# A change to a kernel

A Trainium2 kernel in Tile for eight cores. Each change is traced through the code before it is run; then its result is given, and at the end why.

## The reference

~~~python
import numpy as np
import jax
import jax.numpy as jnp
def _softmax(x, axis=-1):
    return jax.nn.softmax(x, axis=axis)
def _gelu(x):
    return jax.nn.gelu(x, approximate=True)
def _silu(x):
    return jax.nn.silu(x)
def _sigmoid(x):
    return jax.nn.sigmoid(x)
def _layernorm(x, axis=-1, eps=1e-05):
    m = jnp.mean(x, axis=axis, keepdims=True)
    v = jnp.var(x, axis=axis, keepdims=True)
    return (x - m) / jnp.sqrt(v + eps)
def _scatter_add(tgt, idx, src, axis=0):
    return tgt.at[idx].add(src)
def _segment_sum(src, seg, n):
    return jax.ops.segment_sum(src, seg, n)
kernel_name = 'mk_seq_postln_d1_jaxref_r4_2083a7'
def setup_float32(seed: int=0):
    np.random.seed(seed)
    _w = jnp.asarray
    def _L0_attn_setup():
        import jax, jax.numpy as jnp
        import numpy as np
        H = 256
        NH = 16
        HD = H // NH
        B, S = (2, 512)
        key = jax.random.key(0)
        ks = jax.random.split(key, 6)
        std = 0.02
        x = jax.random.normal(ks[0], (B, S, H), dtype=jnp.float32)
        w_qkv = jax.random.normal(ks[1], (3 * H, H), dtype=jnp.float32) * std
        b_qkv = jnp.zeros((3 * H,), dtype=jnp.float32)
        ln_g = jnp.ones((H,), dtype=jnp.float32)
        ln_b = jnp.zeros((H,), dtype=jnp.float32)
        w_ent = jax.random.normal(ks[2], (1, H), dtype=jnp.float32) * std
        b_ent = jnp.zeros((1,), dtype=jnp.float32)
        w_out = jax.random.normal(ks[3], (H, H), dtype=jnp.float32) * std
        b_out = jnp.zeros((H,), dtype=jnp.float32)
        return {'x': x, 'ln_g': ln_g, 'ln_b': ln_b, 'w_qkv': w_qkv, 'b_qkv': b_qkv, 'w_ent': w_ent, 'b_ent': b_ent, 'w_out': w_out, 'b_out': b_out}
    _L0_attn_in = _L0_attn_setup()
    def _L0_ffn_setup():
        import jax, jax.numpy as jnp
        import numpy as np
        BLOCK = 16
        _GRID = jnp.array([0.0, 0.5, 1.0, 1.5, 2.0, 3.0, 4.0, 6.0], dtype=jnp.float32)
        _MID = jnp.array([0.25, 0.75, 1.25, 1.75, 2.5, 3.5, 5.0], dtype=jnp.float32)
        def fp4_quant_dequant(x):
            shape = x.shape
            xb = x.reshape(shape[:-1] + (shape[-1] // BLOCK, BLOCK))
            scale = jnp.max(jnp.abs(xb), axis=-1, keepdims=True) / 6.0
            scale = jnp.maximum(scale, jnp.float32(1e-12))
            xn = xb / scale
            idx = jnp.searchsorted(_MID, jnp.abs(xn))
            q = _GRID[idx] * jnp.sign(xn) * scale
            return q.reshape(shape)
        def fp4_linear(x, w):
            xq = fp4_quant_dequant(x)
            wq = fp4_quant_dequant(w)
            return jnp.einsum('bsk,nk->bsn', xq, wq)
        key = jax.random.key(0)
        k1, k2, k3, k4 = jax.random.split(key, 4)
        H, I = (256, 704)
        x = jax.random.normal(k1, (4, 1024, H), dtype=jnp.float32)
        w_gate = jax.random.normal(k2, (I, H), dtype=jnp.float32) * 0.02
        w_up = jax.random.normal(k3, (I, H), dtype=jnp.float32) * 0.02
        w_down = jax.random.normal(k4, (H, I), dtype=jnp.float32) * 0.02
        return {'x': x, 'w_gate': w_gate, 'w_up': w_up, 'w_down': w_down}
    _L0_ffn_in = _L0_ffn_setup()
    _d = {'L0_attn_x': _L0_attn_in['x'], 'L0_attn_ln_g': _L0_attn_in['ln_g'], 'L0_attn_ln_b': _L0_attn_in['ln_b'], 'L0_attn_w_qkv': _L0_attn_in['w_qkv'], 'L0_attn_b_qkv': _L0_attn_in['b_qkv'], 'L0_attn_w_ent': _L0_attn_in['w_ent'], 'L0_attn_b_ent': _L0_attn_in['b_ent'], 'L0_attn_w_out': _L0_attn_in['w_out'], 'L0_attn_b_out': _L0_attn_in['b_out'], 'L0_ffn_w_gate': _L0_ffn_in['w_gate'], 'L0_ffn_w_up': _L0_ffn_in['w_up'], 'L0_ffn_w_down': _L0_ffn_in['w_down']}
    _x0 = _d['L0_attn_x']
    _d['L0_attn_x'] = jax.random.normal(jax.random.fold_in(jax.random.key(0), 1), (8, 1024, 256), dtype=_x0.dtype)
    del _x0
    return _d
def reference_float32(L0_attn_x, L0_attn_ln_g, L0_attn_ln_b, L0_attn_w_qkv, L0_attn_b_qkv, L0_attn_w_ent, L0_attn_b_ent, L0_attn_w_out, L0_attn_b_out, L0_ffn_w_gate, L0_ffn_w_up, L0_ffn_w_down):
    def _L0_attn_ref(x, ln_g, ln_b, w_qkv, b_qkv, w_ent, b_ent, w_out, b_out):
        import jax, jax.numpy as jnp
        import numpy as np
        H = 256
        NH = 16
        HD = H // NH
        B, S = (2, 512)
        b, s, h = x.shape
        scale = 1.0 / jnp.sqrt(jnp.float32(HD))
        TEMP = 0.1
        mu = jnp.mean(x, axis=-1, keepdims=True)
        var = jnp.mean(jnp.square(x - mu), axis=-1, keepdims=True)
        xn = (x - mu) / jnp.sqrt(var + 1e-06) * ln_g + ln_b
        qkv = xn @ w_qkv.T + b_qkv
        qkv = qkv.reshape(b, s, 3, NH, HD).transpose(2, 0, 3, 1, 4)
        q, k, v = (qkv[0], qkv[1], qkv[2])
        scores = jnp.einsum('bhqd,bhkd->bhqk', q, k) * scale
        causal = jnp.tril(jnp.ones((s, s), dtype=bool))
        scores = jnp.where(causal[None, None], scores, -jnp.inf)
        probs = jax.nn.softmax(scores / TEMP, axis=-1)
        gate = jax.nn.sigmoid(xn @ w_ent.T + b_ent)
        gate = jnp.clip(gate, 0.1, 2.0)[:, None, None, :, 0]
        probs = probs * gate
        out = jnp.einsum('bhqk,bhkd->bhqd', probs, v)
        out = out.transpose(0, 2, 1, 3).reshape(b, s, h)
        return (out @ w_out.T + b_out) * 0.1
    def _L0_ffn_ref(x, w_gate, w_up, w_down):
        import jax, jax.numpy as jnp
        import numpy as np
        BLOCK = 16
        _GRID = jnp.array([0.0, 0.5, 1.0, 1.5, 2.0, 3.0, 4.0, 6.0], dtype=jnp.float32)
        _MID = jnp.array([0.25, 0.75, 1.25, 1.75, 2.5, 3.5, 5.0], dtype=jnp.float32)
        def fp4_quant_dequant(x):
            shape = x.shape
            xb = x.reshape(shape[:-1] + (shape[-1] // BLOCK, BLOCK))
            scale = jnp.max(jnp.abs(xb), axis=-1, keepdims=True) / 6.0
            scale = jnp.maximum(scale, jnp.float32(1e-12))
            xn = xb / scale
            idx = jnp.searchsorted(_MID, jnp.abs(xn))
            q = _GRID[idx] * jnp.sign(xn) * scale
            return q.reshape(shape)
        def fp4_linear(x, w):
            xq = fp4_quant_dequant(x)
            wq = fp4_quant_dequant(w)
            return jnp.einsum('bsk,nk->bsn', xq, wq)
        gate = fp4_linear(x, w_gate)
        y = fp4_linear(x, w_up)
        h = jax.nn.silu(gate) * y
        return fp4_linear(h, w_down)
    x = L0_attn_x
    x = _layernorm(x + _L0_attn_ref(x, L0_attn_ln_g, L0_attn_ln_b, L0_attn_w_qkv, L0_attn_b_qkv, L0_attn_w_ent, L0_attn_b_ent, L0_attn_w_out, L0_attn_b_out), axis=-1)
    x = _layernorm(x + _L0_ffn_ref(x, L0_ffn_w_gate, L0_ffn_w_up, L0_ffn_w_down), axis=-1)
    return x
_drawn_inputs = setup_float32
def setup_float32(seed=0):
    import zlib
    import numpy as np
    out = dict(_drawn_inputs(seed))
    spreads = {'L0_attn_ln_g': (1.0, 0.6),
     'L0_attn_ln_b': (0.0, 0.8),
     'L0_attn_b_qkv': (0.0, 0.8),
     'L0_attn_b_out': (0.0, 0.792)}
    factors = {'L0_attn_w_qkv': 8.0, 'L0_attn_w_ent': 8.0, 'L0_attn_w_out': 8.0}
    for name, (base, spread) in spreads.items():
        noise = np.random.default_rng([zlib.crc32(name.encode()), seed]).standard_normal(out[name].shape)
        drawn = base * np.exp(spread * noise) if base else spread * noise
        out[name] = jnp.asarray(drawn.astype(out[name].dtype))
    for name, factor in factors.items():
        out[name] = (out[name] * factor).astype(out[name].dtype)
    return out
def setup_inputs():
    return {k: jnp.asarray(v).astype(jnp.bfloat16) for k, v in setup_float32(0).items()}
def reference(**inputs):
    out = reference_float32(**{k: v.astype(jnp.float32) for k, v in inputs.items()})
    return jax.tree.map(lambda v: v.astype(jnp.bfloat16), out)
~~~

## The kernel

This version passes the check below.

~~~python
import contextlib
import concourse.bass as bass
import concourse.tile as tile
from concourse import mybir
A = mybir.AluOpType
AF = mybir.ActivationFunctionType
X = mybir.AxisListType.X
F32 = mybir.dt.float32
F16 = mybir.dt.float16
BF = mybir.dt.bfloat16
U16 = mybir.dt.uint16
PSUM = bass.MemoryType.PSUM
P = 128
NT = 8
H = 256
NH = 16
I = 704
IS = I // 8
G = 4
WSLOT = 4 * IS + 6 * 32
SC = 16384.0
RND = 1.5 * 2.0**32
PB = {"s2": 3, "pv": 1}
def input_shard_spec():
    eight = ("core_a", "core_b", "hbm")
    return {
        "L0_attn_x": (eight, None, None),
        "L0_ffn_w_gate": (eight, None),
        "L0_ffn_w_up": (eight, None),
        "L0_ffn_w_down": (eight, None),
    }
def kernel(tc, ins, outs):
    nc = tc.nc
    V, S, T, Q, D = nc.vector, nc.scalar, nc.tensor, nc.gpsimd, nc.sync
    out = outs[0]
    x_d = ins["L0_attn_x"][0]
    wqkv_d = ins["L0_attn_w_qkv"]
    bqkv_d = ins["L0_attn_b_qkv"]
    world = [list(range(8))]
    with contextlib.ExitStack() as es:
        const = es.enter_context(tc.tile_pool(name="const", bufs=1))
        work = es.enter_context(tc.tile_pool(name="work", bufs=4))
        pw = es.enter_context(tc.tile_pool(name="pw", bufs=20))
        ps = es.enter_context(tc.tile_pool(name="ps", bufs=2, space=PSUM))
        def mm(dtype=F32, tag="s2"):
            if dtype == F32:
                return ps.tile([P, 512], F32, name=tag + "f", tag=tag, bufs=PB[tag])
            return ps.tile([P, 1024], dtype, name=tag + "h", tag=tag, bufs=PB[tag])
        def big():
            return ps.tile([P, 2, 512], F32, name="s1", tag="s1", bufs=2)
        warm = const.tile([P, 512], BF, name="warm")
        V.memset(warm[:], 0.0)
        def dummy(n):
            for _ in range(n):
                pt = mm(tag="s2")
                T.matmul(pt[:], warm[:, 0:128], warm[:], start=True, stop=True, skip_group_check=True)
        dummy(14)
        x_sb = const.tile([P, NT, H], BF, name="x_sb")
        xv = x_d.rearrange("(t p) h -> p t h", p=P)
        wq_sb = const.tile([P, 6, H], BF, name="wq_sb")
        wqv = wqkv_d.rearrange("(t p) h -> p t h", p=P)
        wo_sb = const.tile([P, 2, H], BF, name="wo_sb")
        wraw = const.tile([IS, 2, H], BF, name="wraw")
        draw = const.tile([P, 192], BF, name="draw")
        D.dma_start(out=x_sb[:, 0:2, :], in_=xv[:, 0:2, :])
        S.dma_start(out=wq_sb[:, 0:4, :], in_=wqv[:, 0:4, :])
        D.dma_start(out=x_sb[:, 2:4, :], in_=xv[:, 2:4, :])
        S.dma_start(out=x_sb[:, 4:8, :], in_=xv[:, 4:8, :])
        def colvec(name, src):
            b = const.tile([P, 2], BF, name=name + "_b")
            D.dma_start(out=b[:], in_=src.rearrange("(t p) -> p t", p=P))
            f = const.tile([P, 2], F32, name=name + "_f")
            S.copy(f[:], b[:])
            return f
        g_sb = colvec("lng", ins["L0_attn_ln_g"][:])
        b_sb = colvec("lnb", ins["L0_attn_ln_b"][:])
        bqk_b = const.tile([P, 2, G], BF, name="bqk_b")
        V.memset(bqk_b[:], 0.0)
        for r in range(4):
            for s in range(2):
                src = bqkv_d[256 * s : 256 * s + 256].rearrange("(g r d) -> r d g", g=G, r=4)[r]
                D.dma_start(out=bqk_b[32 * r : 32 * r + 16, s, :], in_=src)
        went = const.tile([P, 2], BF, name="went")
        D.dma_start(out=went[:], in_=ins["L0_attn_w_ent"][0].rearrange("(t p) -> p t", p=P))
        bent = const.tile([1, 1], BF, name="bent")
        D.dma_start(out=bent[:], in_=ins["L0_attn_b_ent"][:].unsqueeze(0))
        bv = const.tile([1, H], BF, name="bv")
        D.dma_start(out=bv[:], in_=bqkv_d[512:768].unsqueeze(0))
        bo = const.tile([1, H], BF, name="bo")
        D.dma_start(out=bo[:], in_=ins["L0_attn_b_out"][:].unsqueeze(0))
        S.dma_start(out=wq_sb[:, 4:6, :], in_=wqv[:, 4:6, :])
        S.dma_start(out=wo_sb[:], in_=ins["L0_attn_w_out"].rearrange("(t p) h -> p t h", p=P))
        for s, nm in enumerate(("L0_ffn_w_gate", "L0_ffn_w_up")):
            D.dma_start(out=wraw[:, s, :], in_=ins[nm][:, :])
        V.memset(draw[96:P, 128:192], 0.0)
        for c in range(4):
            n = min(192, I - 192 * c)
            D.dma_start(out=draw[32 * c : 32 * c + 32, 0:n], in_=ins["L0_ffn_w_down"][:, 192 * c : 192 * c + n])
        ident_h = const.tile([P, P], F16, name="ident_h")
        ident_b = const.tile([P, P], BF, name="ident_b")
        ident_f = const.tile([P, P], F32, name="ident_f")
        Q.memset(ident_f[:], 0.0)
        Q.affine_select(out=ident_f[:], in_=ident_f[:], pattern=[[-1, P]], compare_op=A.not_equal, fill=1.0, base=0, channel_multiplier=1)
        V.tensor_copy(ident_b[:], ident_f[:])
        V.tensor_copy(ident_h[:], ident_f[:])
        mk = const.tile([P, 2 * 16 * 32 + 64], BF, name="mk")
        mkL = mk[:, 0:1024].rearrange("p (k b a c) -> p k b a c", k=2, b=4, a=4)
        mkR = mk[:, 1024:1088].rearrange("p (k c) -> p k c", k=2)
        m = slice(0, 32)
        V.memset(mkL[m], 0.0)
        V.memset(mkL[0:1], 1.0)
        V.memset(mkR[m], -1e30)
        Q.affine_select(out=mkR[m, 0, :], in_=mkR[m, 0, :], pattern=[[1, 32]], compare_op=A.is_ge, fill=0.0, base=0, channel_multiplier=-1)
        Q.affine_select(out=mkR[m, 1, :], in_=mkR[m, 1, :], pattern=[[-1, 32]], compare_op=A.is_ge, fill=0.0, base=31, channel_multiplier=-1)
        Q.affine_select(out=mkL[m, 0], in_=mkL[m, 0], pattern=[[1, 4], [-1, 4], [0, 32]], compare_op=A.is_ge, fill=0.0, base=-1, channel_multiplier=0)
        Q.affine_select(out=mkL[m, 1], in_=mkL[m, 1], pattern=[[-1, 4], [1, 4], [0, 32]], compare_op=A.is_ge, fill=0.0, base=-1, channel_multiplier=0)
        for b in range(4):
            Q.affine_select(out=mkL[m, 0, b, b, :], in_=mkL[m, 0, b, b, :], pattern=[[-1, 32]], compare_op=A.not_equal, fill=1.0, base=-1, channel_multiplier=1)
            Q.affine_select(out=mkL[m, 1, b, b, :], in_=mkL[m, 1, b, b, :], pattern=[[1, 32]], compare_op=A.not_equal, fill=1.0, base=-32, channel_multiplier=1)
        for r in range(1, 4):
            D.dma_start(out=mk[32 * r : 32 * r + 32, :], in_=mk[0:32, :])
        ones = const.tile([1, P], BF, name="ones")
        V.memset(ones[:], 1.0)
        nhalf = const.tile([P, 8], F32, name="nhalf")
        V.memset(nhalf[:], -0.5)
        wT = const.tile([P, 2, 2, 512], F16, name="wT")
        V.memset(wT[:], 0.0)
        v_sb = const.tile([P, NT, NH, 32], F16, name="v_sb")
        Q.memset(v_sb[:], 0.0)
        Q.memset(v_sb[:, :, :, 16:17], 1.0)
        bqk = const.tile([P, 2, G], F32, name="bqk")
        S.copy(bqk[:], bqk_b[:])
        onecol = const.tile([P, 1], F32, name="onecol")
        V.tensor_reduce(onecol[:], ident_f[:].rearrange("p (r j) -> p r j", r=4)[:, :, 16:17], mybir.AxisListType.XY, A.add)
        V.scalar_tensor_tensor(bqk[:, 1, :], onecol[:].to_broadcast([P, G]), 32.0, bqk[:, 1, :], A.mult, A.add)
        def masks(dst, r, kind):
            w = slice(32 * r, 32 * r + 32)
            return [
                (dst[:, 128 * g + 32 * b : 128 * g + 32 * b + 32], mkL[w, kind, b].rearrange("p a c -> p (a c)"), mkR[w, kind, :], False)
                for g in range(G) for b in range(4)
            ]
        PASS1, PASS2, SUMS, PREP, POST = 0.0, -0.1, -0.1, 0.3, 0.0
        LAT = {"PE": 0.2, "ACT": 0.17, "DVE": 0.12, "POOL": 0.12}
        clock = dict.fromkeys(LAT, 0.0)
        AVOID = {"ACT": 0.0, "DVE": 0.5, "POOL": 0.0}
        slot_free = {"s1": [0.0, 0.0], "s2": [0.0] * PB["s2"]}
        slot_used = {"s1": 0, "s2": 0}
        fired, tasks, now, chosen, last = {}, [], [0.0], [None], [None]
        def copy(dst, src):
            S.copy(dst, src) if chosen[0] is S else V.tensor_copy(dst, src)
        def op(eng, cost=None, acq=None, n=1, rel=(), hold=False):
            return ("op", eng, cost, acq, n, rel, hold)
        def wait(name, n=1):
            return ("wait", name, n)
        def fire(name, delay=0.0):
            fired.setdefault(name, []).append(now[0] + delay)
        def spawn(gen, prio, held=0):
            task = [gen, now[0], prio, None, held]
            task[3] = next(gen, None)
            if task[3]:
                tasks.append(task)
        def start_of(task):
            while task[3] and task[3][0] == "wait":
                _, name, n = task[3]
                if len(fired.get(name, ())) < n:
                    return None
                task[1] = max(task[1], *fired[name])
                now[0] = task[1]
                task[3] = next(task[0], None)
            if not task[3]:
                return None
            if isinstance(task[3][1], dict):
                eng = min(task[3][1], key=lambda e: max(clock[e], task[1]) + task[3][1][e] + AVOID[e])
            else:
                eng = task[3][1]
            acq, n = task[3][3:5]
            t = max(clock[eng], task[1])
            if acq:
                if slot_used[acq] + n > len(slot_free[acq]):
                    return None
                t = max([t] + slot_free[acq][slot_used[acq] : slot_used[acq] + n])
            return t
        def schedule(until=None):
            while tasks and until not in fired:
                best = None
                for task in list(tasks):
                    t = start_of(task)
                    if t is not None and (best is None or t + (0.0 if task[4] > 0 else task[2]) < best[0]):
                        best = (t + (0.0 if task[4] > 0 else task[2]), t, task)
                tasks[:] = [task for task in tasks if task[3]]
                if best is None:
                    assert not tasks, [(x[0].__name__, x[3]) for x in tasks]
                    return
                _, t, task = best
                _, eng, cost, acq, n, rel, hold = task[3]
                if isinstance(eng, dict):
                    eng, cost = min(eng.items(), key=lambda e: max(clock[e[0]], task[1]) + e[1] + AVOID[e[0]])
                chosen[0] = {"PE": T, "ACT": S, "DVE": V, "POOL": Q}[eng]
                name = task[0].__name__
                if eng == "PE":
                    if {name, last[0]} == {"pass1", "pass2"} and t < clock["PE"] + 0.05:
                        cost = 0.1
                        name = None
                    last[0] = name
                clock[eng] = t + cost
                now[0] = t + cost + LAT[eng]
                k = ()
                if acq:
                    k = tuple((acq, slot_used[acq] + z) for z in range(n))
                    slot_used[acq] += n
                for tag, z in rel:
                    slot_turn[tag][z] = now[0]
                    while len(slot_free[tag]) - SLOTS[tag] in slot_turn[tag]:
                        slot_free[tag].append(slot_turn[tag].pop(len(slot_free[tag]) - SLOTS[tag]))
                task[1] = t if hold else now[0]
                task[4] += (0 if hold else len(k)) - len(rel)
                try:
                    task[3] = task[0].send(k)
                except StopIteration:
                    task[3] = None
                tasks[:] = [x for x in tasks if x[3]]
        SLOTS = {tag: len(v) for tag, v in slot_free.items()}
        slot_turn = {tag: {} for tag in slot_free}
        def stats(src, n):
            mv = work.tile([P, n, 2], F32, name="mv", tag=f"mv{n}", bufs=8)
            for t in range(n):
                st = work.tile([P, 6], F32, name="st", bufs=8)
                V.bn_stats(st[:], src(t))
                V.bn_aggr(mv[:, t, :], st[:])
            return mv
        def rstd_of(mv, n, eps):
            ve = work.tile([P, n], F32, name="ve", tag=f"ve{n}", bufs=8)
            V.tensor_scalar(ve[:], mv[:, :, 1], eps, None, A.add)
            rs = work.tile([P, n], F32, name="rs", tag=f"rs{n}", bufs=8)
            Q.tensor_tensor(rs[:], ve[:], nhalf[:, :n], A.pow)
            return rs
        def rstd_nb(mv, eps):
            ve = work.tile([P, 1], F32, name="vev", bufs=8)
            V.tensor_scalar(ve[:], mv[:, 0, 1:2], eps, None, A.add)
            yield op("POOL", 0.5)
            rs = work.tile([P, 1], F32, name="rsv", bufs=8)
            Q.tensor_tensor(rs[:], ve[:], nhalf[:, 0:1], A.pow)
            yield op("DVE", 0.07)
            nb = work.tile([P, 1], F32, name="nb", bufs=8)
            V.tensor_scalar(nb[:], mv[:, 0, 0:1], rs[:, 0:1], -1.0, A.mult, A.mult)
            return rs, nb
        def quant(dst, src, nb, mul_eng, out_eng, exact_ties=False, floor=1e-12, pfx="x", bufs=2, np_=P):
            n = nb * 16
            b3 = lambda ap: ap.rearrange("p (b e) -> p b e", e=16)
            am = work.tile([P, nb], F32, name="am", tag=pfx + "am", bufs=2 * bufs)[:np_]
            yield op("DVE", 0.2 + n * 0.00104)
            V.tensor_reduce(am, b3(src), X, A.max, apply_absolute_value=True)
            V.tensor_scalar(am, am, SC / 6.0, SC * floor, A.mult, A.max)
            yield op("DVE", 0.07 + nb * 0.0063)
            ri = work.tile([P, nb], F32, name="ri", tag=pfx + "ri", bufs=2 * bufs)[:np_]
            V.reciprocal(ri, am)
            v = work.tile([P, n], F16, name="v", tag=pfx + "v", bufs=bufs)[:np_]
            yield mul_op(mul_eng, n)
            (mul_eng or chosen[0]).tensor_tensor(b3(v), b3(src), ri.unsqueeze(2).to_broadcast([np_, nb, 16]), A.mult)
            u = v.bitcast(U16)
            yield op("DVE", 0.07 + n * 0.00027)
            if exact_ties:
                V.tensor_scalar(u, u, 255, None, A.add)
                V.tensor_scalar(u, u, 0xFE00, None, A.bitwise_and)
            else:
                V.tensor_scalar(u, u, RND, RND, A.add, A.subtract)
            yield mul_op(out_eng, n)
            (out_eng or chosen[0]).tensor_tensor(b3(dst), b3(v), am.unsqueeze(2).to_broadcast([np_, nb, 16]), A.mult)
        def mul_op(eng, n):
            dve, pool = 0.07 + n * 0.00104, 0.14 + n * 0.00167
            return op({"DVE": dve, "POOL": pool}) if eng is None else op("POOL", pool)
        wvT = const.tile([P, 2, H], F16, name="wvT")
        woT = const.tile([P, 2, H], F16, name="woT")
        xb = const.tile([P, NT, H], F16, name="xb")
        def out_bias():
            k = yield op("PE", 0.22, acq="s2")
            pt = mm()
            T.matmul(pt[:, 0:H], ones[:, 0:128], bo[:], start=True, stop=True)
            yield op("ACT", 0.27, rel=k)
            bb = const.tile([P, H], F32, name="bb")
            S.activation(bb[:], pt[:, 0:H], AF.Copy, scale=0.1)
            for t in order:
                yield op("POOL", 0.63)
                Q.tensor_tensor(xb[:, t, :], x_sb[:, t, :], bb[:], A.add)
                fire(("xb", t))
        def vo_weights():
            for kt in range(2):
                k = yield op("PE", 0.54, acq="s2")
                pt = mm(BF)
                for t in range(2):
                    T.transpose(pt[:, 128 * t : 128 * t + 128], wq_sb[:, 4 + t, 128 * kt : 128 * kt + 128], ident_b[:])
                    T.transpose(pt[:, 256 + 128 * t : 384 + 128 * t], wo_sb[:, t, 128 * kt : 128 * kt + 128], ident_b[:])
                yield op("ACT", 0.53, rel=k)
                S.copy(wvT[:, kt, :], pt[:, 0:256])
                S.copy(woT[:, kt, :], pt[:, 256:512])
            fire("vo")
        xnT = const.tile([P, 2, NT * P], F16, name="xnT")
        qT = const.tile([P, G, NT * P], F16, name="qT")
        kT = const.tile([P, G, NT * P], F16, name="kT")
        xhs = {}
        def center(t0, nt, eng):
            if t0:
                yield op("DVE", 0.45 * nt)
            mv = stats(lambda t: x_sb[:, t0 + t, :], nt)
            rs = rstd_of(mv, nt, 1e-6)
            if eng is Q:
                yield op("POOL", 0.5 * nt + 0.3)
                nb = work.tile([P, nt], F32, name="nbx", tag=f"nbx{t0}", bufs=1)
                Q.tensor_tensor(nb[:], mv[:, :, 0], rs[:], A.mult)
                Q.tensor_scalar(nb[:], nb[:], -1.0, None, A.mult)
            for t in range(nt):
                xh = const.tile([P, H], F16, name=f"xh{t0 + t}")
                if eng is V:
                    V.tensor_scalar(xh[:], x_sb[:, t0 + t, :], mv[:, t, 0:1], rs[:, t : t + 1], A.subtract, A.mult)
                else:
                    Q.tensor_scalar(xh[:], x_sb[:, t0 + t, :], rs[:, t : t + 1], nb[:, t : t + 1], A.mult, A.add)
                xhs[t0 + t] = xh
            fire(("xh", t0))
        def prep_qk(t0, nt, early):
            n = nt * P
            hs_ = slice(P * t0, P * t0 + n)
            if not early:
                yield wait(("xh", t0))
            for kt in range(2):
                k = yield op("PE", 0.107 * nt, acq="s2", hold=True)
                pb = mm(F16)
                for t in range(nt):
                    T.transpose(pb[:, 128 * t : 128 * t + 128], xhs[t0 + t][:, 128 * kt : 128 * kt + 128], ident_h[:])
                spawn(qk_x(kt, hs_, pb, n, early, k, ("x", t0)), PREP, 1)
            yield wait(("x", t0), 2)
            for g0 in range(0, G, 4 // nt):
                gs = range(g0, g0 + 4 // nt)
                for s, dst in ((0, qT), (1, kT)):
                    one = early and s
                    k = yield op("PE", 0.86, acq="s1" if one else "s2", hold=True)
                    pt = big()[:, 0] if one else mm()
                    for z, g in enumerate(gs):
                        for kt in range(2):
                            T.matmul(pt[:, n * z : n * z + n], wT[:, kt, s, 128 * g : 128 * g + 128], xnT[:, kt, hs_], start=kt == 0, stop=kt == 1, skip_group_check=True)
                    spawn(qk_b(gs, s, dst, hs_, pt, n, early, k, ("qk", t0)), PREP, 1)
            fire(("prep", t0))
        def qk_x(kt, hs_, pb, n, early, k, ev_):
            if early and kt == 0:
                yield op("DVE", 0.4, rel=k)
                V.tensor_scalar(xnT[:, kt, hs_], pb[:, 0:n], g_sb[:, kt : kt + 1], b_sb[:, kt : kt + 1], A.mult, A.add)
            else:
                yield op("ACT", 0.05 + 0.0011 * n, rel=k)
                S.activation(xnT[:, kt, hs_], pb[:, 0:n], AF.Identity, scale=g_sb[:, kt : kt + 1], bias=b_sb[:, kt : kt + 1])
            fire(ev_)
        def qk_b(gs, s, dst, hs_, pt, n, early, k, ev_):
            yield op("DVE" if early and s else "ACT" if early else {"ACT": 0.72, "DVE": 0.8}, 0.65, rel=k)
            eng = chosen[0]
            for z, g in enumerate(gs):
                if eng is V:
                    V.tensor_scalar(dst[:, g, hs_], pt[:, n * z : n * z + n], bqk[:, s, g : g + 1], None, A.add)
                else:
                    S.activation(dst[:, g, hs_], pt[:, n * z : n * z + n], AF.Identity, bias=bqk[:, s, g : g + 1])
            fire(ev_)
        gate = const.tile([P, NT], F32, name="gate")
        def prep_v(t0, nt):
            yield wait("vo")
            yield wait(("x", t0), 2)
            gs = slice(t0, t0 + nt)
            k = yield op("PE", 0.1 * nt, acq="s2")
            gp = mm()
            for t in range(t0, t0 + nt):
                for kt in range(2):
                    T.matmul(gp[:, t : t + 1], xnT[:, kt, 128 * t : 128 * t + 128], went[:, kt : kt + 1], start=kt == 0, stop=False)
                T.matmul(gp[:, t : t + 1], ones[:, 0:128], bent[:], start=False, stop=True)
            yield op("ACT", 0.06, rel=k)
            S.activation(gate[:, gs], gp[:, gs], AF.Tanh, scale=0.5)
            yield op("DVE", 0.16)
            V.tensor_scalar(gate[:, gs], gate[:, gs], 0.5, 0.5, A.mult, A.add)
            V.tensor_scalar(gate[:, gs], gate[:, gs], 0.1, 2.0, A.max, A.min)
            for t in range(t0, t0 + nt):
                k = yield op("PE", 0.64, acq="s2")
                pt = mm()
                for kt in range(2):
                    T.matmul(pt[:, 0:H], xnT[:, kt, 128 * t : 128 * t + 128], wvT[:, kt, :], start=kt == 0, stop=False)
                T.matmul(pt[:, 0:H], ones[:, 0:128], bv[:], start=False, stop=True)
                yield op("ACT", 0.36, rel=k)
                S.activation(v_sb[:, t, :, 0:16], pt[:, 0:H].rearrange("p (h d) -> p h d", d=16), AF.Copy, scale=gate[:, t : t + 1])
                fire(("v", t))
        wmine = const.tile([P, WSLOT], BF, name="wmine")
        wall = const.tile([P, 8, WSLOT], BF, name="wall")
        def ffn_weights():
            wq = const.tile([IS, 2 * H], BF, name="wq")
            yield from quant(wq[:], wraw[:].rearrange("p s h -> p (s h)"), 32, Q, Q, exact_ties=True, pfx="w", bufs=1, np_=IS)
            dq = const.tile([P, 192], BF, name="dq")
            yield from quant(dq[:], draw[:], 12, Q, Q, exact_ties=True, pfx="d", bufs=1)
            Q.memset(wmine[64:P, 4 * IS + 160 : WSLOT], 0.0)
            k = yield op("PE", 0.4, acq="s2")
            pt = mm(BF)
            for kt in range(2):
                for s in range(2):
                    o = (2 * kt + s) * IS
                    T.transpose(pt[:, o : o + IS], wq[:, s * H + 128 * kt : s * H + 128 * kt + 128], ident_b[:IS, :IS])
            yield op("ACT", 0.4, rel=k)
            S.copy(wmine[:, 0 : 4 * IS], pt[:, 0 : 4 * IS])
            sl = yield op("PE", 0.65, acq="s2")
            pt = mm(BF)
            for k in range(3):
                for p0 in (0, 64):
                    T.transpose(pt[p0 : p0 + 64, 128 * k : 128 * k + 128], dq[:, 64 * k : 64 * k + 64], ident_b[:])
            yield op("ACT", 0.6, rel=sl)
            down = wmine[:, 4 * IS : WSLOT].rearrange("p (a j c) -> p j a c", a=2, j=3)
            for m in range(6):
                c, k = divmod(m, 3)
                w = slice(64 * (m % 2), 64 * (m % 2) + 64)
                n = 2 if m < 5 else 1
                src = pt[w, 128 * k : 128 * k + 128].rearrange("p (a c j) -> p c a j", a=2, c=2)[:, c]
                S.copy(down[w, m // 2, 0:n], src[:, 0:n])
            yield wait(("max", 7))
            yield op("POOL", 0.2)
            with tc.collective(replica_groups=world, shared_outs=[wall[:]], sems=1) as cw:
                (recv,) = cw.sems
                cw.remote_dma_broadcast_einops(wall[:], wmine[:], remote_sem=recv, repeat="R p f -> S p R f")
                cw.wait_inc(recv, 16, acquire=[wall[:]])
            fire("ffn", 5.0)
        def runs(i, u):
            if u == 0:
                for g in range(G):
                    yield g, i, 1, g
                return
            L, e = 4 * (u - 1), 4 * u
            while L < e:
                g, j = divmod(L, i)
                n = min(i - j, e - L)
                yield g, j, n, L - 4 * (u - 1)
                L += n
        def pass1():
            for i in order:
                for t0 in range(2, i + 1, 2):
                    yield wait(("qk", t0), 4)
                nb = i + 1
                qs = slice(P * i, P * i + P)
                bm = work.tile([P, 4, 4 * nb], F32, name="bm", tag="bm", bufs=3, padded_shape=[P, 4, 32])
                todo = [(u, r0) for u in range(nb) for r0 in (0, 2)]
                while todo:
                    u, r0 = next((e for e in todo if e[1] != busy[0]), todo[0])
                    todo.remove((u, r0))
                    busy[0] = None
                    k = yield op("PE", 0.4 if u else 0.9, acq="s1", hold=True)
                    pt = big()
                    for g, j, n, z in runs(i, u):
                        for s in range(2):
                            w = slice(32 * (r0 + s), 32 * (r0 + s) + 32)
                            T.matmul(pt[:, s, 128 * z : 128 * (z + n)], qT[w, g, qs], kT[w, g, 128 * j : 128 * (j + n)], start=u > 0 or g == 0, stop=True, skip_group_check=True)
                    if u == 0:
                        for pair in zip(*[masks(pt[:, s, :], r0 + s, 0) for s in range(2)]):
                            for dst, l, r, st in pair:
                                T.matmul(dst, l, r, start=st, stop=True, skip_group_check=True)
                    spawn(maxima(i, u, r0, bm, pt, k), PASS1, 1)
            fire("pass1")
        def maxima(i, u, r0, bm, pt, k):
            yield op("DVE", 1.13, rel=k)
            V.tensor_reduce(bm[:, r0 : r0 + 2, 4 * u : 4 * u + 4], pt[:].rearrange("p s (b c) -> p s b c", b=4), X, A.max, negate=True)
            fire(("bm", i))
            if len(fired[("bm", i)]) < 2 * (i + 1):
                return
            yield op("DVE", 0.2)
            nm = work.tile([P, NH], F32, name="nm", bufs=2)
            nv = nm[:].rearrange("p (g r) -> p r g", g=G)
            if i == 0:
                V.tensor_copy(nv, bm[:])
            else:
                V.tensor_reduce(nv, bm[:, :, 4:].rearrange("p r (g j) -> p r g j", g=G), X, A.min)
                V.tensor_tensor(nv, nv, bm[:, :, 0:4], A.min)
            qs = slice(P * i, P * i + P)
            k = yield op("PE", 0.22, acq="s2")
            pt = mm()
            T.transpose(pt[0:NH, 0:P], nm[:], ident_f[:])
            yield op("ACT", 0.16, rel=k)
            mT = work.tile([NH, P], F16, name="mT", bufs=2)
            S.activation(mT[:], pt[0:NH, 0:P], AF.Copy, scale=1.0 / 32.0)
            for g in range(G):
                D.dma_start(out=qT[16:P:32, g, qs], in_=mT[4 * g : 4 * g + 4, :])
            fire(("max", i), 2.4)
        busy = [None]
        po_of, pe_of = {}, {}
        def pass2():
            m = 0
            for i in order:
                yield wait(("max", i))
                qs = slice(P * i, P * i + P)
                for u in range(i + 1):
                    if m >= 4:
                        yield wait(("summed", m - 4))
                    for r0 in (2, 0):
                        if "pass1" in fired:
                            k = yield op("PE", 0.4 if u else 0.9, acq="s1", hold=True)
                            both = big()
                            st = [both[:, s, :] for s in range(2)]
                        else:
                            k = yield op("PE", 0.4 if u else 0.9, acq="s2", n=2, hold=True)
                            both = None
                            st = [t[:] for t in (mm(), mm())]
                        for g, j, n, z in runs(i, u):
                            for jj in range(n):
                                c = slice(128 * (z + jj), 128 * (z + jj + 1))
                                for s in range(2):
                                    w = slice(32 * (r0 + s), 32 * (r0 + s) + 32)
                                    T.matmul(st[s][:, c], kT[w, g, 128 * (j + jj) : 128 * (j + jj + 1)], qT[w, g, qs], start=u > 0 or g == 0, stop=True, skip_group_check=True)
                        if u == 0:
                            for pair in zip(*[masks(st[s], r0 + s, 1) for s in range(2)]):
                                for dst, l, r, start in pair:
                                    T.matmul(dst, l, r, start=start, stop=True, skip_group_check=True)
                        busy[0] = r0
                        spawn(exps(m, r0, both, st, k), PASS2, len(k))
                    m += 1
        def exps(m, r0, both, st, k):
            pe = pw.tile([P, 2, 4, P], F16, name="pe", bufs=10)
            if both is not None:
                yield op("ACT", 0.905, rel=k)
                S.activation(pe[:].rearrange("p s a b -> p (s a b)"), both[:].rearrange("p s c -> p (s c)"), AF.Exp, scale=2.5)
            else:
                for s in range(2):
                    yield op("ACT", 0.478, rel=k[s : s + 1])
                    S.activation(pe[:, s].rearrange("p a b -> p (a b)"), st[s], AF.Exp, scale=2.5)
            for s in range(2):
                pe_of[m, r0 + s] = pe[:, s]
            fire(("pe", m))
        def all_sums():
            m = 0
            for i in order:
                for t in range(i + 1):
                    yield wait(("v", t))
                for u in range(i + 1):
                    yield wait(("pe", m), 2)
                    yield op("PE", 0.54)
                    if u == 0:
                        po = ps.tile([P, G, P], F32, name="po", tag="pv", bufs=PB["pv"])
                    for g, j, n, z in runs(i, u):
                        for jj in range(n):
                            for r in range(4):
                                T.matmul(
                                    po[32 * r : 32 * r + 32, g, :], v_sb[:, j + jj, 4 * g + r, :], pe_of[m, r][:, z + jj, :],
                                    start=u == 0 and g == 0, stop=u == i, skip_group_check=True,
                                )
                    fire(("summed", m))
                    m += 1
                yield op("ACT", 0.478)
                ou = const.tile([P, G, P], F16, name=f"ou{i}")
                S.activation(ou[:], po[:], AF.Copy, scale=1.0 / 64.0)
                ou_of[i] = ou
                spawn(post(i), POST + 0.01 * order.index(i))
            fire("attention")
        ou_of = {}
        def layer_norm(dst, src, eps):
            yield op("DVE", 0.75)
            mv = stats(lambda t: src, 1)
            rs, nb = yield from rstd_nb(mv, eps)
            yield op({"ACT": 0.49, "DVE": 0.4})
            if chosen[0] is S:
                S.activation(dst, src, AF.Identity, scale=rs[:, 0:1], bias=nb[:, 0:1])
            else:
                V.tensor_scalar(dst, src, rs[:, 0:1], nb[:, 0:1], A.mult, A.add)
        def post(i):
            ou = ou_of[i]
            idx = order.index(i)
            before = order[idx - LANES] if idx >= LANES else None
            if before is not None:
                yield wait(("part1", before))
            yield wait(("xb", i))
            k = yield op("PE", 0.54, acq="s2")
            pt = mm(F16)
            for g in range(G):
                T.transpose(pt[:, 128 * g : 128 * g + 128], ou[:, g, :], ident_h[:])
            ph = pt[:, 0:512].rearrange("p (h j) -> p h j", j=32)
            yield op("DVE", 0.165)
            rl = work.tile([P, NH], F32, name="rl", bufs=8)
            V.reciprocal(rl[:], ph[:, :, 16])
            yield op("DVE", 0.335, rel=k)
            on = work.tile([P, H], F16, name="on")
            V.tensor_tensor(on[:].rearrange("p (h d) -> p h d", d=16), ph[:, :, 0:16], rl[:].unsqueeze(2).to_broadcast([P, NH, 16]), A.mult)
            k = yield op("PE", 0.21, acq="s2")
            pt = mm(F16)
            for kt in range(2):
                T.transpose(pt[:, 128 * kt : 128 * kt + 128], on[:, 128 * kt : 128 * kt + 128], ident_h[:])
            yield op({"ACT": 0.264, "DVE": 0.335}, rel=k)
            oT = work.tile([P, H], F16, name="oT")
            copy(oT[:], pt[:, 0:H])
            k = yield op("PE", 0.43, acq="s2")
            pa = mm()
            for kt in range(2):
                T.matmul(pa[:, 0:H], oT[:, 128 * kt : 128 * kt + 128], woT[:, kt, :], start=kt == 0, stop=kt == 1)
            yield op("DVE", 0.335, rel=k)
            y = work.tile([P, H], F32, name="y")
            x1 = work.tile([P, H], F32, name="x1", bufs=8)
            V.scalar_tensor_tensor(y[:], pa[:, 0:H], 0.1, xb[:, i, :], A.mult, A.add)
            yield from layer_norm(x1[:], y[:], 1e-5)
            xq = work.tile([P, H], BF, name="xq")
            yield from quant(xq[:], x1[:], 16, None, None, pfx="x", bufs=4)
            k = yield op("PE", 0.21, acq="s2")
            pt = mm(BF)
            for kt in range(2):
                T.transpose(pt[:, 128 * kt : 128 * kt + 128], xq[:, 128 * kt : 128 * kt + 128], ident_b[:])
            yield op({"ACT": 0.264, "DVE": 0.335}, rel=k)
            xqT = work.tile([P, H], BF, name="xqT", bufs=8)
            copy(xqT[:], pt[:, 0:H])
            fire(("part1", i))
            yield wait("ffn")
            if before is not None:
                yield wait(("part2", before))
            twice = "attention" not in fired
            hs = work.tile([P, I], F32, name="hs")
            for c in range(2):
                if "attention" in fired:
                    k = yield op("PE", 1.17, acq="s1", hold=True)
                    both = big()
                    pg = [both[:, s, :] for s in range(2)]
                else:
                    k = yield op("PE", 1.17, acq="s2", n=2, hold=True)
                    pg = [t[:] for t in (mm(), mm())]
                for s in range(2):
                    for kt in range(2):
                        o = (2 * kt + s) * IS
                        T.matmul(
                            pg[s][:, 0 : I // 2].rearrange("p (r j) -> p r j", r=4), xqT[:, 128 * kt : 128 * kt + 128], wall[:, 4 * c : 4 * c + 4, o : o + IS],
                            start=kt == 0, stop=kt == 1,
                        )
                spawn(gated(i, c, pg, hs, k, twice), POST + 0.01 * idx, len(k))
            yield wait(("hs", i), 2)
            hq = work.tile([P, I], BF, name="hq")
            yield from quant(hq[:], hs[:], 44, None, None, floor=2e-12 if twice else 1e-12, pfx="h", bufs=4)
            if before is not None:
                yield wait(("posted", before))
            k = yield op("PE", 0.75, acq="s2")
            pt = mm(BF)
            for j in range(6):
                w = min(128, I - 128 * j)
                T.transpose(pt[:w, 128 * j : 128 * j + 128], hq[:, 128 * j : 128 * j + w], ident_b[:])
            fire(("part2", i))
            yield op({"ACT": 0.74, "DVE": 0.93}, rel=k)
            hqT = work.tile([P, 6, P], BF, name="hqT")
            copy(hqT[:, 0:5, :], pt[:, 0:640].rearrange("p (j q) -> p j q", q=P))
            copy(hqT[0:64, 5, :], pt[0:64, 640:768])
            k = yield op("PE", 1.39, acq="s2")
            pf = mm()
            for j in range(6):
                w = min(128, I - 128 * j)
                o = 4 * IS + 32 * j
                T.matmul(pf[:, 0:H].rearrange("p (r c) -> p r c", r=8), hqT[:w, j, :], wall[:w, :, o : o + 32], start=j == 0, stop=j == 5)
            yield op("DVE", 0.335, rel=k)
            y2 = work.tile([P, H], F32, name="y2")
            yo = const.tile([P, H], BF, name=f"yo{i}")
            V.scalar_tensor_tensor(y2[:], pf[:, 0:H], 0.5 if twice else 1.0, x1[:], A.mult, A.add)
            yield from layer_norm(yo[:], y2[:], 1e-5)
            fire(("posted", i))
            yield op("POOL", 0.1)
            cc = ccs[0]
            cc.remote_dma_broadcast_einops(ev[i][:], yo[:], remote_sem=cc.sems[i], repeat="R p f -> S p R f")
            sent.append(i)
            if len(sent) > 1:
                store(sent[-2])
        def store(i):
            ccs[0].wait_inc(ccs[0].sems[i], 16, acquire=[ev[i][:]])
            D.dma_start(out=out.rearrange("b (t p) h -> t p b h", p=P)[i], in_=ev[i][:])
        def gated(i, c, pg, hs, k, twice):
            w = I // 2
            yield op("ACT", 0.344)
            sg = work.tile([P, w], F32, name="sg")
            if twice:
                S.activation(sg[:], pg[0][:, 0:w], AF.Tanh, scale=0.5)
                yield op("DVE", 0.435)
                V.scalar_tensor_tensor(sg[:], sg[:], 1.0, pg[0][:, 0:w], A.add, A.mult)
            else:
                S.activation(sg[:], pg[0][:, 0:w], AF.Silu)
            yield op("DVE", 0.435, rel=k)
            V.tensor_tensor(hs[:, w * c : w * c + w], sg[:], pg[1][:, 0:w], A.mult)
            fire(("hs", i))
        order = [1, 3, 5, 7, 6, 4, 2, 0]
        LANES = 4
        ev = [const.tile([P, 8, H], BF, name=f"ev{i}") for i in range(NT)]
        ccs, sent = [], []
        with tc.manual_schedule(engines={mybir.EngineType.PE, mybir.EngineType.DVE, mybir.EngineType.Activation}):
            for _ in center(0, 2, V):
                pass
            for kt in range(2):
                pt = mm(BF)
                for t in range(4):
                    T.transpose(pt[:, 128 * t : 128 * t + 128], wq_sb[:, t, 128 * kt : 128 * kt + 128], ident_b[:])
                for s in range(2):
                    S.copy(
                        wT[:, kt, s, :].rearrange("p (g r j) -> p g r j", g=G, r=4)[:, :, :, 0:16],
                        pt[:, 256 * s : 256 * s + 256].rearrange("p (g r j) -> p g r j", g=G, r=4),
                    )
            spawn(prep_qk(0, 2, True), PREP)
            schedule()
            clock.update(dict.fromkeys(clock, max(clock.values())))
            now[0] = max(clock.values())
            spawn(pass1(), PASS1)
            spawn(pass2(), PASS2)
            spawn(all_sums(), SUMS)
            spawn(center(2, 2, Q), PREP - 0.4)
            spawn(center(4, 2, Q), PREP - 0.4)
            spawn(center(6, 2, Q), PREP - 0.4)
            spawn(prep_qk(2, 2, False), PREP - 0.4)
            spawn(vo_weights(), PREP + 0.01 - 0.4)
            spawn(prep_v(0, 2), PREP + 0.02 - 0.4)
            spawn(prep_qk(4, 2, False), PREP + 0.03 - 0.4)
            spawn(prep_qk(6, 2, False), PREP + 0.035 - 0.4)
            spawn(prep_v(2, 2), PREP + 0.04 - 0.4)
            spawn(prep_v(4, 2), PREP + 0.05 - 0.4)
            spawn(prep_v(6, 2), PREP + 0.055 - 0.4)
            spawn(ffn_weights(), PREP + 0.06)
            spawn(out_bias(), PREP + 0.07)
            schedule("ffn")
            with tc.collective(replica_groups=world, shared_outs=[e[:] for e in ev], sems=8) as cc:
                ccs.append(cc)
                schedule()
                store(sent[-1])
~~~

## The check

Each version is built for the chip and then run in the instruction-level simulator with its race detector on. The run must end, and the outputs must be finite and agree with the reference within bounds. A version can fail by a data race, a semaphore race, a deadlock, NaN or inf, wrong values, a read of memory that it has not written, or a refusal by the build. The simulator fills memory that was never written with NaN and refuses most reads of bytes that still belong to an earlier tile. Tile gives a tile its slot at its first write; tiles of one tag take their slots in the order in which the code first writes them, while other ready work may be reordered; a deadlock over slots is found when the kernel is built.

## Change 1, to the kernel above

~~~diff
--- before.py
+++ after.py
@@ -139,6 +139,7 @@
                 (dst[:, 128 * g + 32 * b : 128 * g + 32 * b + 32], mkL[w, kind, b].rearrange("p a c -> p (a c)"), mkR[w, kind, :], False)
                 for g in range(G) for b in range(4)
             ]
+        C4, C6, VO = -0.1, 0.05, 0.3
         PASS1, PASS2, SUMS, PREP, POST = 0.0, -0.1, -0.1, 0.3, 0.0
         LAT = {"PE": 0.2, "ACT": 0.17, "DVE": 0.12, "POOL": 0.12}
         clock = dict.fromkeys(LAT, 0.0)
@@ -369,9 +370,9 @@
                 T.matmul(gp[:, t : t + 1], ones[:, 0:128], bent[:], start=False, stop=True)
             yield op("ACT", 0.06, rel=k)
             S.activation(gate[:, gs], gp[:, gs], AF.Tanh, scale=0.5)
-            yield op("DVE", 0.16)
-            V.tensor_scalar(gate[:, gs], gate[:, gs], 0.5, 0.5, A.mult, A.add)
-            V.tensor_scalar(gate[:, gs], gate[:, gs], 0.1, 2.0, A.max, A.min)
+            yield op("POOL", 0.4)
+            Q.tensor_scalar(gate[:, gs], gate[:, gs], 0.5, 0.5, A.mult, A.add)
+            Q.tensor_scalar(gate[:, gs], gate[:, gs], 0.1, 2.0, A.max, A.min)
             for t in range(t0, t0 + nt):
                 k = yield op("PE", 0.64, acq="s2")
                 pt = mm()
@@ -488,11 +489,11 @@
                         yield wait(("summed", m - 4))
                     for r0 in (2, 0):
                         if "pass1" in fired:
-                            k = yield op("PE", 0.4 if u else 0.9, acq="s1", hold=True)
+                            k = yield op("PE", 0.4, acq="s1", hold=True)
                             both = big()
                             st = [both[:, s, :] for s in range(2)]
                         else:
-                            k = yield op("PE", 0.4 if u else 0.9, acq="s2", n=2, hold=True)
+                            k = yield op("PE", 0.4, acq="s2", n=2, hold=True)
                             both = None
                             st = [t[:] for t in (mm(), mm())]
                         for g, j, n, z in runs(i, u):
@@ -501,14 +502,10 @@
                                 for s in range(2):
                                     w = slice(32 * (r0 + s), 32 * (r0 + s) + 32)
                                     T.matmul(st[s][:, c], kT[w, g, 128 * (j + jj) : 128 * (j + jj + 1)], qT[w, g, qs], start=u > 0 or g == 0, stop=True, skip_group_check=True)
-                        if u == 0:
-                            for pair in zip(*[masks(st[s], r0 + s, 1) for s in range(2)]):
-                                for dst, l, r, start in pair:
-                                    T.matmul(dst, l, r, start=start, stop=True, skip_group_check=True)
                         busy[0] = r0
-                        spawn(exps(m, r0, both, st, k), PASS2, len(k))
+                        spawn(exps(m, u, r0, both, st, k), PASS2, len(k))
                     m += 1
-        def exps(m, r0, both, st, k):
+        def exps(m, u, r0, both, st, k):
             pe = pw.tile([P, 2, 4, P], F16, name="pe", bufs=10)
             if both is not None:
                 yield op("ACT", 0.905, rel=k)
@@ -517,6 +514,10 @@
                 for s in range(2):
                     yield op("ACT", 0.478, rel=k[s : s + 1])
                     S.activation(pe[:, s].rearrange("p a b -> p (a b)"), st[s], AF.Exp, scale=2.5)
+            if u == 0:
+                yield op("POOL", 1.3)
+                flat = pe[:].rearrange("p s a b -> p (s a) b")
+                Q.affine_select(out=flat, in_=flat, pattern=[[0, 8], [1, P]], compare_op=A.is_ge, fill=0.0, base=0, channel_multiplier=-1)
             for s in range(2):
                 pe_of[m, r0 + s] = pe[:, s]
             fire(("pe", m))
@@ -692,17 +693,15 @@
             spawn(pass1(), PASS1)
             spawn(pass2(), PASS2)
             spawn(all_sums(), SUMS)
-            spawn(center(2, 2, Q), PREP - 0.4)
-            spawn(center(4, 2, Q), PREP - 0.4)
-            spawn(center(6, 2, Q), PREP - 0.4)
-            spawn(prep_qk(2, 2, False), PREP - 0.4)
-            spawn(vo_weights(), PREP + 0.01 - 0.4)
-            spawn(prep_v(0, 2), PREP + 0.02 - 0.4)
-            spawn(prep_qk(4, 2, False), PREP + 0.03 - 0.4)
-            spawn(prep_qk(6, 2, False), PREP + 0.035 - 0.4)
-            spawn(prep_v(2, 2), PREP + 0.04 - 0.4)
-            spawn(prep_v(4, 2), PREP + 0.05 - 0.4)
-            spawn(prep_v(6, 2), PREP + 0.055 - 0.4)
+            spawn(center(2, 2, Q), -0.6)
+            spawn(prep_qk(2, 2, False), -0.5)
+            spawn(center(4, 2, Q), -0.4)
+            spawn(prep_qk(4, 2, False), C4)
+            spawn(center(6, 2, Q), C6)
+            spawn(prep_qk(6, 2, False), C6)
+            spawn(vo_weights(), VO)
+            for t0 in range(0, NT, 2):
+                spawn(prep_v(t0, 2), VO + 0.01 + 0.01 * t0)
             spawn(ffn_weights(), PREP + 0.06)
             spawn(out_bias(), PREP + 0.07)
             schedule("ffn")
~~~

### Trace

1. The hunks in order.
 - New constants `C4, C6, VO = -0.1, 0.05, 0.3`. They are Python numbers used only as priorities.
 - `prep_v`: two `tensor_scalar` on `gate[:, gs]` move from V to Q, and the model cost becomes POOL 0.4. SBUF F32, no PSUM.
 - `pass2`: the model cost is always 0.4. The kind 1 mask matmuls into `st[s]` (tag s1 or s2) go away. `u` is passed to `exps`.
 - `exps`: for `u == 0` a Pool `affine_select` runs in place over `pe` ([P, 2, 4, P] F16, tag pe, bufs 10) after the exponentials.
 - Spawns: the same tasks with other priorities and another order.

2. `gate` on Pool. The writer before it is `S.activation(gate[:, gs], gp[:, gs], AF.Tanh, scale=0.5)`, which moves the value out of PSUM, so Pool sees SBUF only. The Trainium skill (PSUM) says GpSimd cannot touch PSUM, and neither operand is there. The second Pool instruction reads what the first wrote. Each partition belongs to the same Q7 core in both, so no other core's share is involved, and Tile tracks the dependency. The reader is `scale=gate[:, t : t + 1]` on ACT, after both in the code. The passing `center` already uses a two-operation `Q.tensor_scalar`, though with mult and add. Max and min with immediates are ordinary arithmetic here. For t0=0, 2, 4, 6 the slices are disjoint pairs of columns. Closed.

3. Are PSUM contents complete without the mask matmuls? For u=0, `runs` yields `(g, i, 1, g)` for g=0..3, so columns 0..127, 128..255, 256..383 and 384..511 are all written in each `st[s]`. `start=u > 0 or g == 0` gives start at g=0, which clears the bank's bits. Groups 1..3 find clear bits and overwrite their own columns. The masks came later with start False and only added. Without them the bank holds s minus the row maximum, finite everywhere. For i=7, u=1: L=0..4, g=0, j=0..3, columns 0..511, unchanged. The two row groups s=0,1 write different banks in both branches (`both[:, s, :]` is 2 KiB per s, or two `mm()` tiles). No bank is shared by two row tiles. Closed.

4. Is the select the right triangle? The scores are `kT` stationary and `qT` moving, so the partition is the key and the last free axis is the query. `flat` is [P, 8, P], with (s a) merging contiguous axes. The condition is `0*z + 1*q - 1*p >= 0`: p=0 keeps all q, p=64 keeps q=64..127, p=127 keeps q=127 only. That is key ≤ query within diagonal block j=i. u=0 holds exactly the four diagonal blocks for each of r0, r0+1, and `exps` runs for r0=2 and r0=0, so all 16 heads are covered. For u>0, j runs below i and needs no mask. Closed.

5. What enters the select? The row maximum still comes from `pass1`, which keeps its kind 0 masks, so it covers causal keys only. Masked scores can exceed it. The weights are multiplied by 8 (std 0.16) over 256 normalised inputs, so q and k have a spread of several units and a 16-term score has a spread of tens. Times `scale=2.5`, a masked exponent passes 11, the F16 limit, and often 88. So the exponential gives inf, or a saturated number, at masked places of `pe`. Query row 0 of tile 0, with a single causal key, is the plainest case. Does that inf survive? `affine_select` replaces by `fill=0.0`, it does not multiply, so no inf times 0 arises. The same instruction builds the identity in the passing code. Every inf position has key > query, since causal exponents are at most about 0 apart from the F16 rounding of the maximum. All of them are overwritten. The output stays finite. Whether the simulator objects to a transient inf in an intermediate write is not settled by the code: the check text asks finite outputs but lists NaN or inf as a failure. This stays open as the principal risk.

6. Who reads `pe`, and when? `pe_of[m, r0 + s] = pe[:, s]` and `fire(("pe", m))` now follow the select, and `all_sums` waits for two fires before it emits its matmuls. The code order is exp, select, matmul on one tile, and Tile places ACT to Pool to PE semaphores. The two exponentials on the non-`both` branch write s=0 and s=1, and the select emitted after both covers the two. No read can come before it. Closed.

7. Slots of `pe`. `wait(("summed", m - 4))` lets at most m-3..m be live before sums, which is 4×2 = 8 tiles against `bufs=10`. The Pool step lengthens a life but adds no tile. First writes remain ACT writes. PSUM is released at the exponential (`rel=k`), before the Pool op, so no s1 or s2 slot waits for Pool in the model. Closed.

8. Can Pool's place in the collectives close a cycle? `ffn_weights` broadcasts after `("max", 7)` and then waits for eight cores. Later selects sit behind that wait if it occupies Pool. The remote sends need `wmine` and earlier work only, never a later select, and every core has the same program. In the second collective, `store(sent[-2])` waits for a tile each core has already sent by that point in its program. No cycle follows. The Pool multiplies of `quant` sit in the same region.

9. Priorities. Do `prep_qk` and `pass1` still meet? `pass1` for i=3 waits `("qk", 2)`, 4, and the fires come from `qk_b`: two groupings times s, 4 in all. `prep_qk(6)` waits `("xh", 6)` from `center(6)`, which has no wait. `prep_v` waits `"vo"` and `("x", t0)`, 2. `vo_weights` has no wait. `schedule` takes the smallest t + priority (t alone for a task that holds a slot) and never drops a task, so a low priority delays only. A held s2 slot is released by spawned ACT/DVE tasks that need no further slot first. No wait lost its fire. The assertion on leftover tasks is not reached.

10. Do leftovers or removed blocks matter? `mkL[m, 1]` and `mkR[m, 1]` are still written and copied by DMA but no longer read, which is harmless. `masks` keeps its pass1 call. The only caller of `exps` passes six arguments in the new order. SBUF growth is nil.

11. Legality of the new Pool operand: SBUF F16 in and out, three dimensions with partitions from dim 0, steps 128 and 1 in the free axes. It is in place with identical patterns, so each element is read before it is written. Closed.

12. Weighing. The access most at risk is the select on `pe` after an overflowing exponential. `fill=0.0`, by selection, clears the overflowed entries before `fire(("pe", m))`. No race, slot cycle or wrong triangle was found. The remaining doubt is a finite check on the exponential's own write, where inf is practically certain. The printed requirement is on outputs, so a pass is forecast with moderate confidence.

Verdict before the run: it passes the check (chance of passing: 60 in 100).

### Result

The version produced NaN or inf.

~~~text
concourse.bass_interp.WorkerFailure: Worker process crashed during simulation: 1 (exit code 1), 2 (exit code 1), 3 (exit code 1), 4 (exit code 1), 5 (exit code 1), 6 (exit code 1), 7 (exit code 1), 8 (exit code 1)
Worker 1 raised bass_rust.NonfiniteError: dt.float32@s2f_706_set:[[512, 128], [1, 512]]_acted has 33 nonfinite elements, 0.05035400390625%
(The other workers' errors are in this exception's `raised`, and on stderr.)
~~~

## Trying a fix

Step 5 found it: masked future keys overflow the exponential before the select. The message counts 33 nonfinite elements in 512 columns × 128 partitions of `s2f`, the `mm()` branch. Clamping scores at 4.0 for `u == 0` caps `exp(2.5 * 4)` near 22026 in both branches.

~~~diff
--- before.py
+++ after.py
@@ -508,4 +508,8 @@
         def exps(m, u, r0, both, st, k):
             pe = pw.tile([P, 2, 4, P], F16, name="pe", bufs=10)
+            if u == 0:
+                for s in range(2):
+                    yield op("DVE", 0.66)
+                    V.tensor_scalar(st[s], st[s], 4.0, None, A.min)
             if both is not None:
                 yield op("ACT", 0.905, rel=k)
~~~

Every diagonal exponential now stays below 65504, the F16 limit. Causal scores exceed zero only by the rounding of the stored maximum, so 4.0 leaves them alone, and the select clears the clamped ones. Each DVE step is in place on F32 PSUM, takes no slot and precedes the release. At most 8 of 10 `pe` slots stay live. The remaining risk is a second fault hidden in the Pool steps or the new order. Chance of passing: 86 in 100.

The patched version passed the check.

The run confirms that bounding the diagonal scores before the exponential is enough for the check, and that the Pool select, the Pool `gate` and the new priorities pass along with it; the patched version was not run on a chip. The patch cures the overflow. It adds two DVE passes over PSUM per `r0` at `u == 0`. The select puts zeros over the masked entries with or without the clamp, so the clamp changes no value that `all_sums` reads; what it makes finite is the intermediate result that the check looks at.

## Why change 1 failed

The deciding rule comes from the message: the activation's own result has to be finite, even where a later instruction overwrites it. Before the change the kind 1 masks kept this rule, adding -1e30 to every non-causal score before `AF.Exp`, so those exponentials were 0.

On a chip only the checker objects: ScalarE writes inf, and the select puts `fill=0.0` over every such entry before `all_sums` reads it (not run).

The trace in hindsight. Step 5 had the overflow, and step 12 called inf "practically certain". Step 12 then set it aside with "The printed requirement is on outputs", without weighing the check's own list, which step 5 had cited. That list names "NaN or inf" apart from "wrong values" and does not tie it to outputs. Read with step 5's arithmetic, it made a failure by NaN or inf the likelier result before the run.

Step 5 named both F16's limit, about 11, and 88. The reported tensor is float32, whose exponential overflows past about 88.7, so the second limit is the one reported. Step 5's "often" is too strong for it: in the reported tile 33 entries passed it, out of 4 × 8128 = 32512 masked ones.

Step 8 treats the weights' `cw.wait_inc` as possibly holding Pool. By default it executes nothing and holds no engine, so later selects do not queue behind it; accesses to `wall` wait. Its conclusion of no cycle agrees with the patched version, which ran to the end with the selects in place.

To carry over. When a mask moves from before an exponential to a select after it, check whether the masked scores can exceed the subtracted maximum by enough to overflow float32 or the type of the tile written, F16 here. This checker rejects a float32 inf at the activation, even if a later instruction overwrites it. A clamp before the exponential, above every causal score and low enough that its own exponential is finite, keeps the select usable.
